# A change to a kernel

A Trainium2 kernel in raw Bass. Each change is traced through the code before it is run; then its result is given, and at the end why.

## The inputs

From the reference program:

~~~python
kernel_name = 'mk_cond_seq_d2_seqx_r4_04b5e0'
~~~

The reference program's inputs, by name, type and shape:

~~~text
x: float32 [2, 1024, 256]
cond_1024: float32 [2, 256]
mask_BxS_bk1: bool [2, 1024]
L0_cond_qkv_w: float32 [768, 256]
L0_cond_qkv_b: float32 [768]
L0_cond_proj_w: float32 [256, 256]
L0_cond_proj_b: float32 [256]
L0_cond_fc1_w: float32 [1024, 256]
L0_cond_fc1_b: float32 [1024]
L0_cond_fc2_w: float32 [256, 1024]
L0_cond_fc2_b: float32 [256]
L0_cond_ada_w: float32 [1536, 256]
L0_cond_ada_b: float32 [1536]
L1_cond_ln_g: float32 [256]
L1_cond_ln_b: float32 [256]
L1_cond_Wg: float32 [256, 256]
L1_cond_bg: float32 [256]
L1_cond_Wb: float32 [256, 256]
L1_cond_bb: float32 [256]
L1_cond_Wqkv: float32 [768, 256]
L1_cond_bqkv: float32 [768]
L1_cond_Wp: float32 [256, 256]
L1_cond_bp: float32 [256]
L1_cond_W1: float32 [1024, 256]
L1_cond_b1: float32 [1024]
L1_cond_W2: float32 [256, 1024]
L1_cond_b2: float32 [256]
~~~

## The kernel

This version passes the check below. Parts that the changes do not touch are left out, as marked.

~~~python
import math
from contextlib import ExitStack
import concourse.bass as bass
from concourse import mybir
ALU = mybir.AluOpType
ACT = mybir.ActivationFunctionType
AX = mybir.AxisListType
F32 = mybir.dt.float32
BF16 = mybir.dt.bfloat16
U8 = mybir.dt.uint8
P = 128
B, N, C = 2, 1024, 256
H, HD = 16, 16
MLP = 4 * C
TT = N // P
CC = C // P
HG = 4
GROUPS = H // HG
QW = 512
QH = N // QW
TQ = QW // P
KT = N // P
ITEMS = GROUPS * QH
FC = MLP // P
TB = 4
BW = N // TB
LAYERS = 2
UNITS = LAYERS * B
EPS = (1e-6, 1e-5)
GELU_SCALE = (2.0 / math.pi) ** 0.5
GELU_CUBE = 0.044715
MASKED = -float(2 ** 30)
PARTS_Q = (0, 0, 0, 1, 1, 2)
PARTS_K = (0, 1, 2, 0, 1, 0)
ROW_MASK = len(PARTS_Q) * HD
ROW_MAX = ROW_MASK + 1
ROWS = ROW_MAX + 3
VW = HD + 1
CW = 32
SLOTS = 3
COLS = dict(qk0=0, qk1=4, fc1=8, mod=16, lng=28, lnb=30)
NCOLS = 32
ROWV = ("v0", "v1", "proj0", "proj1", "fc2", "gate_msa", "gate_mlp", "gamma", "beta", "ln_g", "ln_b")
def schedule():
    plan = []
    def norm(u, k):
        return [[("stats", u, k, 0)], [("stats", u, k, 1)],
                *[[("xn", u, k, th)] + [("lnT", u, k, th, cc) for cc in range(CC)] for th in range(2)]]
    def before(u):
        steps = [*norm(u, 0), *[[("qk", u, j), ("qk", u, j + 1)] for j in (0, 4, 2, 6)]]
        steps[-1].append(("bias_in", u, 0))
        return steps
    def after(u):
        def half(th):
            return [[("opT", u, th, cc) for cc in range(CC)], [("proj", u, t) for t in range(4 * th, 4 * th + 4)]]
        if u >= B:
            return [*half(0), [("stats", u, 1, 0)], *half(1), [("stats", u, 1, 1)], *[[("fin", u, t)] for t in range(TT)]]
        n = norm(u, 1)
        steps = [*half(0), n[0], *half(1), *n[1:]]
        steps[-1].append(("bias_in", u, 1))
        for tb in range(TB):
            f = [[("fc1", u, tb, k)] for k in range(4)]
            g = [[("tanh", u, tb, k)] for k in range(4)]
            o = [[("gelu", u, tb, k)] for k in range(4)]
            steps += [f[0] + f[1], g[0] + g[1], o[0] + o[1] + f[2] + f[3], g[2] + g[3], o[2] + o[3],
                      [("fc2", u, tb, 0), ("fc2", u, tb, 1)]]
        return steps
    def scores_max(u, i, m):
        u, i = u + i // ITEMS, i % ITEMS
        return [("smax", u, i, m)] if u < UNITS else []
    def after_max(kind, u, i):
        u, i = u + i // ITEMS, i % ITEMS
        return [(kind, u, i)] if u < UNITS else []
    plan += [("mod",)] + [("rows", b, k) for b in range(B) for k in range(4)]
    for steps in before(0):
        plan += steps
    plan += [("load", 0, 0), ("load", 0, 1), ("load", 0, 2)]
    side = [[("v", 0, t)] for t in range(TT)] + before(1)
    for s in range(16):
        for k in range(4):
            plan += scores_max(0, s // 8, 4 * (s % 8) + k)
            if k % 2:
                plan += side.pop(0) if side else []
        if s == 7:
            plan += [("neg", 0, 0)]
        if s == 10:
            plan += [("mrow", 0, 0)]
    plan += [("neg", 0, 1)]
    for steps in side:
        plan += steps
    for u in range(UNITS):
        side = [[]] + (after(u - 1) if u > 0 else []) + (before(u + 1) if 0 < u < UNITS - 1 else [])
        for i in range(ITEMS):
            for s in range(KT):
                plan += [("st", u, i, s, 0), ("st", u, i, s, 1)]
                plan += scores_max(u, i + 2, 4 * s)
                plan += [("st", u, i, s, 2), ("st", u, i, s, 3)]
                plan += scores_max(u, i + 2, 4 * s + 1)
                if s > 0:
                    plan.append(("pv", u, i, s - 1))
                elif i > 0:
                    plan += [("pv", u, i - 1, KT - 1), ("evac", u, i - 1)]
                elif u > 0:
                    plan += [("pv", u - 1, ITEMS - 1, KT - 1), ("evac", u - 1, ITEMS - 1)]
                plan += scores_max(u, i + 2, 4 * s + 2)
                if u > 0 and i == 0 and s == 0:
                    plan.append(("v", u, KT - 1))
                if i == ITEMS - 1 and s > 0 and u + 1 < UNITS:
                    plan.append(("v", u + 1, s - 1))
                if side:
                    plan += side.pop(0)
                plan += scores_max(u, i + 2, 4 * s + 3)
                if s == 1 and u * ITEMS + i > 0:
                    plan.append(("oT", *divmod(u * ITEMS + i - 1, ITEMS)))
                if s == 2:
                    plan += after_max("mrow", u, i + 1)
                if s == 7:
                    plan += after_max("neg", u, i + 2)
                if (i, s) == (0, 1) and u > 0:
                    plan.append(("load", u, 2))
                if (i, s) == (2, 1):
                    plan.append(("load", u, 3))
                if (i, s) == (5, 3) and u + 1 < UNITS:
                    plan.append(("load", u + 1, 0))
                if (i, s) == (6, 1) and u + 1 < UNITS:
                    plan.append(("load", u + 1, 1))
        assert not side
    u = UNITS - 1
    plan += [("pv", u, ITEMS - 1, KT - 1), ("evac", u, ITEMS - 1), ("oT", u, ITEMS - 1)]
    for steps in after(u):
        plan += steps
    return plan
def taker(e):
    kind = e[0]
    if kind in ("mod", "rows", "v", "oT", "proj", "fc2"):
        return "dve"
    if kind == "qk":
        return "dve" if e[1] // B == 0 and e[2] < 4 else "act"
    if kind in ("lnT", "mrow", "opT", "fc1"):
        return "act"
    return None
def build(nc, x, cT, mask, adaT, WgT, WbT, qkvT0, qkvT1, projT0, projT1, fc1T, fc2T, cols, rows, out):
    plan = schedule()
    jobs, taken = {}, {"dve": 0, "act": 0}
    order = []
    for e in plan:
        if (w := taker(e)) is not None:
            taken[w] += 1
            jobs[e] = (len(order), w, taken[w])
            order.append(e)
    def count(kind, *before):
        n = 0
        for e in plan:
            if e[0] == kind:
                n += 1
                if e == (kind, *before):
                    return n
        raise ValueError((kind, before))
    counts = {}
# ... lines 160 to 162 left out
        counts[e] = seen[e[0]]
    scratch = nc.dram_tensor("qk_parts", (2, 2, 3, C, N), BF16, kind="Internal").ap()
    mask_rows = nc.dram_tensor("mask_rows", (3, 2, N), BF16, kind="Internal").ap()
    with ExitStack() as ctx:
        def sb(name, shape, dt=F32):
            return ctx.enter_context(nc.sbuf_tensor(name, shape, dt))
        def bank(name):
            return ctx.enter_context(nc.psum_tensor(name, [P, 512], F32))
        def sem(name):
            return ctx.enter_context(nc.semaphore(name))
# ... lines 173 to 181 left out
        qs = [sb(f"qs{i}", [P, HG, N], BF16) for i in range(SLOTS)]
        ks = [sb(f"ks{i}", [P, HG, N], BF16) for i in range(SLOTS)]
        va = sb("va", [P, KT, H, VW])
        prob = sb("prob", [P, 2, HG, QW])
        mx = sb("mx", [P, 2, HG * TQ, 2])
        negm = sb("negm", [P, 2, HG * TQ])
        mpart = sb("mpart", [P, 2, 3, HG * TQ], BF16)
        mrow = sb("mrow", [3 * HG, 2, QW], BF16)
# ... lines 190 to 192 left out
        oT = sb("oT", [P, CC, N])
# ... lines 194 to 200 left out
        col = sb("col", [P, NCOLS])
# ... lines 202 to 205 left out
        l1c = sb("l1c", [P, 4, B])
        cs = sb("cs", [P, CC, B])
        sig = sb("sig", [P, 2, CC, B])
        sc = sb("sc", [P, CC, B])
        vq = sb("vq", [P, B, N], BF16)
        idf = sb("idf", [P, P])
        idb = sb("idb", [P, P], BF16)
        wada = prob[:, :, :, :].rearrange("p a h q -> p (a h q)")[:, 0:CC * 6 * C].rearrange("p (k n) -> p k n", k=CC)
        gef = ge[:, :, :].rearrange("p f t -> p (f t)")
        wg = gef[:, 0:512].rearrange("p (k n) -> p k n", k=CC)
        wb = gef[:, 512:1024].rearrange("p (k n) -> p k n", k=CC)
        scB = gef[:, 1024:1536].rearrange("p (k b n) -> p k b n", k=CC, b=B)
        cB = gef[:, 1536:2048].rearrange("p (k b n) -> p k b n", k=CC, b=B)
        m8 = xn[:, :, :].rearrange("p t c -> p (t c)").bitcast(U8)[:, 0:B * N].rearrange("p (b n) -> p b n", b=B)
        mk8 = xn[:, :, :].rearrange("p t c -> p (t c)").bitcast(U8)[0:B, B * N:(B + 1) * N]
        mk = otok[:, :, :].rearrange("p t c -> p (t c)").bitcast(BF16)[0:3, 0:2 * N].rearrange("p (s n) -> p s n", s=2)
        A = [bank(f"A{i}") for i in range(3)]
        acc = bank("acc")
        M = [bank(f"M{i}") for i in range(2)]
        J = [bank(f"J{i}") for i in range(2)]
        s_x = [sem(f"s_x{b}") for b in range(B)]
        s_small = sem("s_small")
        s_ada = sem("s_ada")
        s_w = {n: sem(f"s_w_{n}") for n in ("qkv0", "qkv1", "proj0", "proj1", "fc1", "fc2")}
        s_id = sem("s_id")
        s_const = sem("s_const")
        s_ones = sem("s_ones")
        s_act0 = sem("s_act0")
        s_dve0 = sem("s_dve0")
        s_mask = sem("s_mask")
        s_acc = sem("s_acc")
# ... lines 237 to 246 left out
        rstd_done = sem("rstd_done")
# ... lines 248 to 253 left out
        exp_done = sem("exp_done")
        pv_done = sem("pv_done")
        acc_out = sem("acc_out")
        mx_full = sem("mx_full")
        mx_out = sem("mx_out")
        neg_done = sem("neg_done")
        mpart_done = sem("mpart_done")
# ... lines 261 to 267 left out
        block = ctx.enter_context(nc.Block())
        def slot(u, g):
            return (u * GROUPS + g) % SLOTS
        def loads(u, g):
            return (u * GROUPS + g) // SLOTS + 1
        def item(u, i):
            return u * ITEMS + i
        def wait_bank(eng, e):
            n = jobs[e][0]
            if n >= 2:
                _, w, c = jobs[order[n - 2]]
                eng.wait_ge(job_out[w], c)
            return J[n % 2]
        def job_ready(eng, e):
            eng.wait_ge(job_full, jobs[e][0] + 1)
            return J[jobs[e][0] % 2]
        def job_taken(eng, e):
            _, w, c = jobs[e]
            eng.wait_ge(job_out[w], c)
        LOADS = 2 * len(PARTS_Q) + 2
        @block.sync
        def _(sp):
            for b in range(B):
                if b == 1:
                    sp.dma_start(wada, adaT.rearrange("(k p) n -> p k n", p=P)).then_inc(s_ada, 16)
                    sp.dma_start(wg, WgT.rearrange("(k p) n -> p k n", p=P)).then_inc(s_ada, 16)
                    sp.dma_start(wb, WbT.rearrange("(k p) n -> p k n", p=P)).then_inc(s_ada, 16)
                sp.dma_start(xs[:, b * TT:(b + 1) * TT, :], x[b].rearrange("(t p) c -> p t c", p=P)).then_inc(s_x[b], 16)
            for name, dst, src, k in (("qkv0", wqkv[0], qkvT0, CC), ("proj0", wproj[0], projT0, CC), ("fc1", wfc1, fc1T, CC),
                                      ("fc2", wfc2, fc2T, FC), ("qkv1", wqkv[1], qkvT1, CC), ("proj1", wproj[1], projT1, CC)):
                sp.dma_start(dst[:, :, :], src.rearrange("(k p) n -> p k n", p=P)).then_inc(s_w[name], 16)
            def store_parts(u, j):
                n = counts[("qk", u, j)]
                sp.wait_ge(parts_done, n)
                if u >= 2 and j == 0:
                    for g in range(GROUPS):
                        sp.wait_ge(loaded[slot(u - 2, g)], 16 * LOADS * loads(u - 2, g))
                side, cc, th = j // 4, j // 2 % 2, j % 2
                dst = scratch[u % 2, side, :, cc * P:(cc + 1) * P, th * 512:(th + 1) * 512]
                sp.dma_start(dst.rearrange("r c n -> c r n"), parts[:, (n - 1) % 2, :, :]).then_inc(stored[(n - 1) % 2], 16)
            def load_group(u, g):
                s = slot(u, g)
                jn = counts[("qk", u, 5 if g < 2 else 7)]
                for k in range(2):
                    sp.wait_ge(stored[k], 16 * (jn // 2))
                n = u * GROUPS + g
                if n >= SLOTS:
                    pu, pg = divmod(n - SLOTS, GROUPS)
                    sp.wait_ge(st_full, counts[("st", pu, 2 * pg + 1, 7, 3)])
                    sp.wait_ge(mx_full, counts[("smax", pu, 2 * pg + 1, 31)])
                rows_h = slice(g * HG * HD, (g + 1) * HG * HD)
                for dst, side, which in ((qs[s], 0, PARTS_Q), (ks[s], 1, PARTS_K)):
                    for r, part in enumerate(which):
                        sp.dma_start(dst[r * HD:(r + 1) * HD, :, :],
                                     scratch[u % 2, side, part, rows_h, :].rearrange("(h d) n -> d h n", d=HD)).then_inc(loaded[s], 16)
                kind = u if u < B else 2
                for side, dst in enumerate((qs[s], ks[s])):
                    sp.dma_start(dst[ROW_MASK:ROW_MASK + 1, :, :],
                                 mask_rows[kind:kind + 1, side:side + 1, :].to_broadcast([1, HG, N])).then_inc(loaded[s], 16)
            def put_max(u, i):
                e = ("mrow", u, i)
                job_taken(sp, e)
                s, qh = slot(u, i // 2), i % 2
                k = item(u, i) % 2
                for part in range(3):
                    sp.dma_start(qs[s][ROW_MAX + part:ROW_MAX + part + 1, :, qh * QW:(qh + 1) * QW],
                                 mrow[part * HG:(part + 1) * HG, k, :]).then_inc(mrow_in[k], 16)
            sp.wait_ge(s_mask, 1)
            sp.dma_start(mask_rows, mk).then_inc(s_mrows, 16)
# ... lines 337 to 349 left out
            for k in range(4):
                sp.wait_ge(s_out[k], 16 * B * TT // 4)
        @block.tensor
        def _(pe):
            def mod():
                pe.wait_ge(s_dve0, 1)
                pe.wait_ge(s_ada, 48)
                bank_ = wait_bank(pe, ("mod",))
                chunks = [(wada, sc, m) for m in (0, 1, 2, 3, 6, 7, 8, 9)] + [(wg, cs, 0), (wg, cs, 1), (wb, cs, 0), (wb, cs, 1)]
                for n, (w, v, m) in enumerate(chunks):
                    for k in range(CC):
                        mm = pe.matmul(bank_[:, n * B:(n + 1) * B], w[:, k, m * P:(m + 1) * P], v[:, k, :],
                                       start=(k == 0), stop=(k == CC - 1))
                mm.then_inc(job_full, 1)
            def rows_(b, n):
                bank_ = wait_bank(pe, ("rows", b, n))
                w, v = ((wada[:, :, 2 * C:3 * C], scB), (wada[:, :, 5 * C:6 * C], scB), (wg, cB), (wb, cB))[n]
                for k in range(CC):
                    mm = pe.matmul(bank_[:, 0:C], v[:, k, b, :], w[:, k, :], start=(k == 0), stop=(k == CC - 1))
                mm.then_inc(job_full, 1)
            def lnT(e):
                _, u, k, th, cc = e
                bank_ = wait_bank(pe, e)
                pe.wait_ge(xn_done, 4 * counts[("xn", u, k, th)])
                for t in range(4):
                    mm = pe.transpose(bank_[:, t * P:(t + 1) * P], xn[:, t, cc * P:(cc + 1) * P], idf[:, :])
                mm.then_inc(job_full, 1)
            def qk(e):
                _, u, j = e
                side, cc, th = j // 4, j // 2 % 2, j % 2
                bank_ = wait_bank(pe, e)
                pe.wait_ge(s_w[f"qkv{u // B}"], 16)
                job_taken(pe, ("lnT", u, 0, th, CC - 1))
                for k in range(CC):
                    mm = pe.matmul(bank_[:, :], wqkv[u // B][:, k, side * C + cc * P:side * C + (cc + 1) * P],
                                   hT[:, k, th * 512:(th + 1) * 512], start=(k == 0), stop=(k == CC - 1))
                mm.then_inc(job_full, 1)
            def v(e):
                _, u, t = e
                bank_ = wait_bank(pe, e)
                for k in range(CC):
                    mm = pe.matmul(bank_[:, 0:C], hT[:, k, t * P:(t + 1) * P], wqkv[u // B][:, k, 2 * C:3 * C],
                                   start=(k == 0), stop=(k == CC - 1))
                mm.then_inc(job_full, 1)
            def smax(e):
                _, u, i, m = e
                n = counts[e]
                h, qt, kh = m // 8, m // 2 % 4, m % 2
                s, q0 = slot(u, i // 2), (i % 2) * QW + qt * P
                if m == 0:
                    pe.wait_ge(loaded[s], 16 * LOADS * loads(u, i // 2))
                if n > 2:
                    pe.wait_ge(mx_out, n - 2)
                pe.matmul(M[(n - 1) % 2][:, :], qs[s][0:ROW_MAX, h, q0:q0 + P], ks[s][0:ROW_MAX, h, kh * 512:(kh + 1) * 512],
                          start=True, stop=True).then_inc(mx_full, 1)
            def mrow_(e):
                bank_ = wait_bank(pe, e)
                k = item(e[1], e[2]) % 2
                pe.wait_ge(mpart_done, item(e[1], e[2]) + 1)
                for t in range(TQ):
                    mm = pe.matmul(bank_[0:3 * HG, t * P:(t + 1) * P],
                                   mpart[:, k, :, :].rearrange("p r (h t) -> p (r h) t", t=TQ)[:, :, t], idb[:, :],
                                   start=True, stop=True)
                mm.then_inc(job_full, 1)
            def st(e):
                _, u, i, s, h = e
                n = counts[e]
                sl, q0 = slot(u, i // 2), (i % 2) * QW
                if s == 0 and h == 0:
                    k = item(u, i)
                    pe.wait_ge(mrow_in[k % 2], 48 * (k // 2 + 1))
                if n > 3:
                    pe.wait_ge(exp_done, n - 3)
                pe.matmul(A[(n - 1) % 3][:, :], ks[sl][0:ROWS, h, s * P:(s + 1) * P], qs[sl][0:ROWS, h, q0:q0 + QW],
                          start=True, stop=True).then_inc(st_full, 1)
            def pv(e):
                _, u, i, s = e
                n = counts[e]
                pe.wait_ge(exp_done, HG * n)
                if i == 0:
                    job_taken(pe, ("v", u, s))
                if s == 0:
                    if item(u, i) > 0:
                        pe.wait_ge(acc_out, item(u, i))
                    else:
                        pe.wait_ge(s_acc, 1)
                for h in range(HG):
                    mm = pe.matmul(acc[h * CW:h * CW + VW, :], va[:, s, (i // 2) * HG + h, :], prob[:, (n - 1) % 2, h, :],
                                   start=(s == 0), stop=(s == KT - 1), skip_group_check=True)
                mm.then_inc(pv_done, 1)
            def oT_(e):
                bank_ = wait_bank(pe, e)
                n = item(e[1], e[2])
                pe.wait_ge(acc_out, n + 1)
                for t in range(TQ):
                    mm = pe.transpose(bank_[:, t * P:(t + 1) * P], oraw[:, n % 2, t * P:(t + 1) * P], idf[:, :])
                mm.then_inc(job_full, 1)
            def opT(e):
                _, u, th, cc = e
                bank_ = wait_bank(pe, e)
                job_taken(pe, ("oT", u, ITEMS - 2 + th))
                for t in range(4):
                    mm = pe.transpose(bank_[:, t * P:(t + 1) * P], otok[:, 4 * th + t, cc * P:(cc + 1) * P], idf[:, :])
                mm.then_inc(job_full, 1)
            def proj(e):
                _, u, t = e
                bank_ = wait_bank(pe, e)
                pe.wait_ge(s_w[f"proj{u // B}"], 16)
                job_taken(pe, ("opT", u, t // 4, CC - 1))
                for k in range(CC):
                    mm = pe.matmul(bank_[:, 0:C], oT[:, k, t * P:(t + 1) * P], wproj[u // B][:, k, :],
                                   start=(k == 0), stop=(k == CC - 1))
                mm.then_inc(job_full, 1)
            def fc1(e):
                _, u, tb, f2 = e
                bank_ = wait_bank(pe, e)
                pe.wait_ge(s_w["fc1"], 16)
                job_taken(pe, ("lnT", u, 1, tb // 2, CC - 1))
                for f in range(2):
                    for k in range(CC):
                        c0 = (2 * f2 + f) * P
                        mm = pe.matmul(bank_[:, f * BW:(f + 1) * BW], wfc1[:, k, c0:c0 + P], hT[:, k, tb * BW:(tb + 1) * BW],
                                       start=(k == 0), stop=(k == CC - 1))
                mm.then_inc(job_full, 1)
            def fc2(e):
                _, u, tb, t = e
                bank_ = wait_bank(pe, e)
                pe.wait_ge(s_w["fc2"], 16)
                pe.wait_ge(gelu_done, counts[("gelu", u, tb, FC // 2 - 1)])
                for f in range(FC):
                    mm = pe.matmul(bank_[:, 0:C], ge[:, f, t * P:(t + 1) * P], wfc2[:, f, :], start=(f == 0), stop=(f == FC - 1))
                mm.then_inc(job_full, 1)
            pe.wait_ge(s_id, 2)
            does = dict(lnT=lnT, qk=qk, v=v, smax=smax, mrow=mrow_, st=st, pv=pv, oT=oT_, opT=opT, proj=proj, fc1=fc1, fc2=fc2)
            for e in plan:
                if e[0] == "mod":
                    mod()
                elif e[0] == "rows":
                    rows_(e[1], e[2])
                elif e[0] in does:
                    does[e[0]](e)
        @block.scalar
        def _(act):
            act.dma_start(cs[:, :, :], cT.rearrange("(k p) b -> p k b", p=P)).then_inc(s_small, 16)
            act.dma_start(col[:, :], cols).then_inc(s_small, 16)
            act.dma_start(row[:, :, :], rows.rearrange("(o r) c -> o r c", o=1).to_broadcast([P, len(ROWV), C])).then_inc(s_small, 16)
            act.dma_start(mk8, mask).then_inc(s_small, 16)
            act.dma_start(m8, mask.rearrange("(o b) n -> o b n", o=1).to_broadcast([P, B, N])).then_inc(s_small, 16)
            act.wait_ge(s_small, 80)
            act.activation(sig[:, 0, :, :], cs[:, :, :], ACT.Exp, scale=-1.0).then_inc(s_act0, 1)
            def lnT(e):
                _, u, k, th, cc = e
                if u == 0 and k == 0:
                    act.wait_ge(s_modc, 1)
                if u < B:
                    a, b_ = modc[:, 4 * k + 2 + cc, u % B:u % B + 1], modc[:, 4 * k + cc, u % B:u % B + 1]
                else:
                    a, b_ = l1c[:, cc, u % B:u % B + 1], l1c[:, 2 + cc, u % B:u % B + 1]
                bank_ = job_ready(act, e)
                act.activation(hT[:, cc, th * 512:(th + 1) * 512], bank_[:, :], ACT.Identity, bias=b_, scale=a).then_inc(job_act, 1)
            def qk(e):
                _, u, j = e
                n = counts[e]
                side, cc = j // 4, j // 2 % 2
                c0 = COLS[f"qk{u // B}"] + 2 * side + cc
                bank_ = job_ready(act, e)
                if n > 2:
                    act.wait_ge(parts_done, n - 2)
                act.activation(qf[:, (n - 1) % 2, :], bank_[:, :], ACT.Identity, bias=col[:, c0:c0 + 1]).then_inc(job_act, 1)
            def mrow_(e):
                k = item(e[1], e[2])
                bank_ = job_ready(act, e)
                if k >= 2:
                    act.wait_ge(mrow_in[k % 2], 48 * (k // 2))
                act.activation(mrow[:, k % 2, :], bank_[0:3 * HG, :], ACT.Identity).then_inc(job_act, 1)
            def st(e):
                _, u, i, s, h = e
                n = counts[e]
                step = (n - 1) // HG
                act.wait_ge(st_full, n)
                if step >= 2:
                    act.wait_ge(pv_done, step - 1)
                act.activation(prob[:, step % 2, h, :], A[(n - 1) % 3][:, :], ACT.Exp).then_inc(exp_done, 1)
            def evac(e):
                n = item(e[1], e[2])
                act.wait_ge(pv_done, KT * (n + 1))
                if n >= 2:
                    job_taken(act, ("oT", *divmod(n - 2, ITEMS)))
                act.activation(oraw[:, n % 2, :], acc[:, :], ACT.Identity).then_inc(acc_out, 1)
            def opT(e):
                _, u, th, cc = e
                bank_ = job_ready(act, e)
                act.activation(oT[:, cc, th * 512:(th + 1) * 512], bank_[:, :], ACT.Identity).then_inc(job_act, 1)
            def fc1(e):
                _, u, tb, f2 = e
                bank_ = job_ready(act, e)
                if u == 0 and tb == 0 and f2 == 0:
                    act.wait_ge(s_rows, 1)
                if tb > 0:
                    act.wait_ge(job_full, jobs[("fc2", u, tb - 1, 1)][0] + 1)
                n = counts[e]
                if n > 2:
# ... lines 552 to 557 left out
            def tanh(e):
                n = counts[e]
                g = gi[:, (n - 1) % 2, :, :]
                act.wait_ge(cube_done, n)
                act.activation(g, g, ACT.Tanh, scale=GELU_SCALE).then_inc(tanh_done, 1)
            does = dict(lnT=lnT, mrow=mrow_, st=st, evac=evac, opT=opT, fc1=fc1, tanh=tanh)
            for e in plan:
                if e[0] in does:
                    does[e[0]](e)
                elif e[0] == "qk" and taker(e) == "act":
                    qk(e)
        @block.vector
        def _(dve):
            own = [0]
            def link(ins):
                own[0] += 1
                ins.then_inc(dve_self, 1)
                dve.wait_ge(dve_self, own[0])
            R = {n: row[:, k, :] for k, n in enumerate(ROWV)}
            dve.wait_ge(s_act0, 1)
            link(dve.tensor_scalar(sig[:, 1, :, :], sig[:, 0, :, :], 1.0, None, ALU.add))
            link(dve.reciprocal(sig[:, 0, :, :], sig[:, 1, :, :]))
            link(dve.tensor_tensor(sc[:, :, :], cs[:, :, :], sig[:, 0, :, :], ALU.mult))
            dve.tensor_copy(scB, sc[:, :, :].rearrange("p k (b o) -> p k b o", o=1).to_broadcast([P, CC, B, P]))
            dve.tensor_copy(cB, cs[:, :, :].rearrange("p k (b o) -> p k b o", o=1).to_broadcast([P, CC, B, P])).then_inc(s_dve0, 1)
            dve.memset(acc[:, :], 0.0).then_inc(s_acc, 1)
            link(dve.memset(mk[:, 0, :], 1.0))
            link(dve.memset(mk[:, 1, :], 0.0))
            dve.tensor_copy(mk[0:B, 0, :], mk8)
            dve.tensor_scalar(mk[0:B, 1, :], mk8, -1.0, -MASKED, ALU.add, ALU.mult).then_inc(s_mask, 1)
            link(dve.tensor_scalar(vq[:, :, :], m8, float(HD) ** -0.5, None, ALU.mult))
            def mod():
                bank_ = job_ready(dve, ("mod",))
                bias = col[:, COLS["mod"]:COLS["mod"] + 12].rearrange("p (n o) -> p n o", o=1).to_broadcast([P, 12, B])
                own[0] += 0
                dve.tensor_tensor(modc[:, :, :], bank_[:, 0:12 * B].rearrange("p (n b) -> p n b", b=B), bias, ALU.add).then_inc(job_dve, 1)
                dve.wait_ge(job_dve, jobs[("mod",)][2])
                link(dve.tensor_scalar(modc[:, 2:4, :], modc[:, 2:4, :], 1.0, None, ALU.add))
                link(dve.tensor_scalar(modc[:, 6:8, :], modc[:, 6:8, :], 1.0, None, ALU.add))
                for cc in range(CC):
                    g, b_ = (col[:, COLS[n] + cc:COLS[n] + cc + 1] for n in ("lng", "lnb"))
                    dve.tensor_scalar(l1c[:, cc, :], modc[:, 8 + cc, :], g, None, ALU.mult)
                    link(dve.tensor_scalar(l1c[:, 2 + cc, :], modc[:, 8 + cc, :], b_, None, ALU.mult))
                dve.tensor_tensor(l1c[:, 2:4, :], l1c[:, 2:4, :], modc[:, 10:12, :], ALU.add).then_inc(s_modc, 1)
            def rows_(b, n):
# ... lines 603 to 605 left out
                dve.tensor_tensor(gate[:, b, n, :], bank_[:, 0:C], R[name], ALU.add).then_inc(job_dve, 1)
                dve.wait_ge(job_dve, jobs[e][2])
                if n < 2:
                    link(dve.tensor_tensor(gbias[:, b, n, :], gate[:, b, n, :], R[("proj0", "fc2")[n]], ALU.mult))
                if n == 1:
                    link(dve.tensor_scalar(gate[:, b, n, :], gate[:, b, n, :], 0.5, None, ALU.mult))
                if n == 3:
# ... lines 613 to 616 left out
                    if b == B - 1:
                        dve.memset(rec[:, :, :, :], 0.0).then_inc(s_rows, 1)
            def stats(e):
                _, u, k, th = e
                b = u % B
                if k == 0 and u < B:
                    dve.wait_ge(s_x[b], 16)
                for t in range(4 * th, 4 * th + 4):
                    i = dve.bn_stats(stat[:, t, :], xs[:, b * TT + t, :])
                link(i)
                for t in range(4 * th, 4 * th + 4):
                    i = dve.bn_aggr(mv[:, t, :], stat[:, t, :])
                i.then_inc(stats_done, 1)
                dve.wait_ge(stats_done, counts[e])
            def xn_(e):
                _, u, k, th = e
                dve.wait_ge(rstd_done, counts[("stats", u, k, th)])
                n = counts[e]
                if n > 1:
                    prev = [p for p in plan[:plan.index(e)] if p[0] == "lnT"][-1]
                    dve.wait_ge(job_full, jobs[prev][0] + 1)
                if th == 0 and (before := sum(p[0] == "fin" for p in plan[:plan.index(e)])):
                    for k4 in range(4):
                        dve.wait_ge(s_out[k4], 16 * before // 4)
                for t in range(4):
                    tt = 4 * th + t
                    dve.tensor_scalar(xn[:, t, :], xs[:, (u % B) * TT + tt, :], mv[:, tt, 0:1], rstd[:, 1, tt:tt + 1],
                                      ALU.subtract, ALU.mult).then_inc(xn_done, 1)
            def qk(e):
                _, u, j = e
                n = counts[e]
                cc, th = j // 2 % 2, j % 2
                c0 = COLS["qk0"] + cc
                bank_ = job_ready(dve, e)
                if n > 2:
                    dve.wait_ge(parts_done, n - 2)
                dve.scalar_tensor_tensor(out=qf[:, (n - 1) % 2, :], in0=bank_[:, :], scalar=col[:, c0:c0 + 1],
                                         in1=vq[:, u, th * 512:(th + 1) * 512], op0=ALU.add, op1=ALU.mult).then_inc(job_dve, 1)
            def v(e):
                _, u, t = e
                bank_ = job_ready(dve, e)
                if u > 0:
                    dve.wait_ge(pv_done, counts[("pv", u - 1, ITEMS - 1, t)])
                dve.tensor_tensor(va[:, t, :, 0:HD], bank_[:, 0:C].rearrange("p (h d) -> p h d", h=H),
                                  R[f"v{u // B}"].rearrange("p (h d) -> p h d", h=H), ALU.add).then_inc(job_dve, 1)
            def smax(e):
                _, u, i, m = e
                n = counts[e]
                dve.wait_ge(mx_full, n)
                dve.tensor_reduce(mx[:, item(u, i) % 2, m // 2, m % 2:m % 2 + 1], M[(n - 1) % 2][:, :], AX.X, ALU.max).then_inc(mx_out, 1)
            def neg(e):
                k = item(e[1], e[2])
                dve.wait_ge(mx_out, counts[("smax", e[1], e[2], 31)])
                if k >= 2:
                    dve.wait_ge(mpart_done, k - 1)
                dve.tensor_reduce(negm[:, k % 2, :], mx[:, k % 2, :, :], AX.X, ALU.max, negate=True).then_inc(neg_done, 1)
                dve.wait_ge(neg_done, k + 1)
            def oT_(e):
                _, u, i = e
                k = item(u, i)
                bank_ = job_ready(dve, e)
                o = bank_[:, :].rearrange("p (t h w) -> p t h w", t=TQ, w=CW)
# ... lines 679 to 682 left out
                g, qh = i // 2, i % 2
                if i < 2 and u > 0:
                    dve.wait_ge(job_full, jobs[("opT", u - 1, i, CC - 1)][0] + 1)
                dst = otok[:, qh * TQ:(qh + 1) * TQ, g * HG * HD:(g + 1) * HG * HD].rearrange("p t (h d) -> p t h d", h=HG)
                dve.tensor_tensor(dst, o[:, :, :, 0:HD], r.rearrange("p t (h o) -> p t h o", o=1).to_broadcast([P, TQ, HG, HD]),
                                  ALU.mult).then_inc(job_dve, 1)
            def residual(e, t, k):
# ... lines 690 to 694 left out
                if u < B:
                    link(dve.tensor_tensor(tmp[:, t % 2, :], bank_[:, 0:C], gate[:, u % B, k, :], ALU.mult))
                    dve.tensor_tensor(xt, tmp[:, t % 2, :], xt, ALU.add).then_inc(job_dve, 1)
                else:
                    dve.tensor_tensor(xt, bank_[:, 0:C], xt, ALU.add).then_inc(job_dve, 1)
                if t % 4 == 3:
                    dve.wait_ge(job_dve, jobs[e][2])
            def gelu(e):
                _, u, tb, f2 = e
                n = counts[e]
                dve.wait_ge(tanh_done, n)
                y = ge[:, 2 * f2:2 * f2 + 2, :]
                dve.scalar_tensor_tensor(out=y, in0=gi[:, (n - 1) % 2, :, :], scalar=1.0, in1=y, op0=ALU.add,
                                         op1=ALU.mult).then_inc(gelu_done, 1)
            def fin(e):
                _, u, t = e
                b = u % B
                k = t % 4
                n = counts[e]
                if t == 0:
                    dve.wait_ge(rstd_done, counts[("stats", u, 1, 1)])
                if n > 4:
                    dve.wait_ge(s_out[k], 16 * ((n - 1) // 4))
                    dve.wait_ge(fin_x, n - 4)
                link(dve.tensor_scalar(xn[:, k, :], xs[:, b * TT + t, :], mv[:, t, 0:1], rstd[:, 1, t:t + 1], ALU.subtract, ALU.mult))
                link(dve.tensor_tensor(xn[:, k, :], xn[:, k, :], gate[:, b, 2, :], ALU.mult))
                link(dve.tensor_tensor(xn[:, k, :], xn[:, k, :], gate[:, b, 3, :], ALU.add))
                dve.tensor_tensor(xn[:, k, :], xn[:, k, :], xs[:, b * TT + t, :], ALU.add).then_inc(fin_x, 1)
            does = dict(stats=stats, xn=xn_, v=v, smax=smax, neg=neg, oT=oT_, fin=fin, gelu=gelu)
            for e in plan:
                if e[0] == "mod":
                    mod()
                elif e[0] == "rows":
                    rows_(e[1], e[2])
                elif e[0] == "proj":
                    residual(e, e[2], 0)
                elif e[0] == "fc2":
                    residual(e, 2 * e[2] + e[3], 1)
                elif e[0] == "qk" and taker(e) == "dve":
                    qk(e)
                elif e[0] in does:
                    does[e[0]](e)
        @block.gpsimd
        def _(pool):
            own = [0]
            def link(ins):
                own[0] += 1
                ins.then_inc(pool_self, 1)
                pool.wait_ge(pool_self, own[0])
# ... lines 744 to 749 left out
            for s in range(SLOTS):
                pool.memset(ks[s][ROW_MASK:ROWS, :, :], 1.0).then_inc(s_ones, 1)
                pool.wait_ge(s_ones, s + 1)
            pool.memset(power[:, :], -0.5).then_inc(s_const, 1)
            link(pool.memset(va[:, :, :, HD:VW], 1.0))
            def stats(e):
                _, u, k, th = e
                ts = slice(4 * th, 4 * th + 4)
                pool.wait_ge(stats_done, counts[e])
                pool.wait_ge(s_const, 1)
                readers = [p for p in plan[:plan.index(e)] if p[0] == "fin" or p[0] == "xn" and p[3] == th]
                if readers and readers[-1][0] == "xn":
                    pool.wait_ge(xn_done, 4 * counts[readers[-1]])
                elif readers:
                    pool.wait_ge(fin_x, counts[readers[-1]])
                link(pool.tensor_scalar(rstd[:, 0, ts], mv[:, ts, 1], EPS[u // B], 1.0, ALU.add, ALU.mult))
                pool.tensor_tensor(rstd[:, 1, ts], rstd[:, 0, ts], power[:, ts], ALU.pow).then_inc(rstd_done, 1)
            def qk(e):
                n = counts[e]
                k = (n - 1) % 2
                job_taken(pool, e)
                if n > 2:
                    pool.wait_ge(stored[k], 16 * ((n - 1) // 2))
                f = qf[:, k, :]
                link(pool.tensor_scalar(parts[:, k, 0, :], f, 1.0, 0.0, ALU.mult, ALU.add))
                link(pool.tensor_tensor(f, f, parts[:, k, 0, :], ALU.subtract))
                link(pool.tensor_scalar(parts[:, k, 1, :], f, 1.0, 0.0, ALU.mult, ALU.add))
                pool.tensor_tensor(parts[:, k, 2, :], f, parts[:, k, 1, :], ALU.subtract).then_inc(parts_done, 1)
            def neg(e):
                n = item(e[1], e[2])
                k = n % 2
                pool.wait_ge(neg_done, n + 1)
                if n >= 2:
                    pool.wait_ge(job_full, jobs[("mrow", *divmod(n - 2, ITEMS))][0] + 1)
                f = negm[:, k, :]
                link(pool.tensor_scalar(mpart[:, k, 0, :], f, 1.0, 0.0, ALU.mult, ALU.add))
                link(pool.tensor_tensor(f, f, mpart[:, k, 0, :], ALU.subtract))
                link(pool.tensor_scalar(mpart[:, k, 1, :], f, 1.0, 0.0, ALU.mult, ALU.add))
                pool.tensor_tensor(mpart[:, k, 2, :], f, mpart[:, k, 1, :], ALU.subtract).then_inc(mpart_done, 1)
            def bias_in(e):
                _, u, k = e
                pool.wait_ge(xn_done, 4 * counts[("xn", u, k, 1)])
                if u == 0 and k == 0:
                    pool.wait_ge(s_rows, 1)
                bias = gbias[:, u % B, k, :] if u < B else row[:, ROWV.index("proj1"), :]
                for t in range(TT):
                    xt = xs[:, (u % B) * TT + t, :]
                    i = pool.tensor_tensor(xt, xt, bias, ALU.add)
                i.then_inc(biased, 1)
            def fc1(e):
                _, u, tb, f2 = e
                n = counts[e]
                g = gi[:, (n - 1) % 2, :, :]
                job_taken(pool, e)
                link(pool.tensor_scalar(g, g, GELU_CUBE, 1.0, ALU.mult, ALU.add))
                pool.tensor_tensor(g, g, ge[:, 2 * f2:2 * f2 + 2, :], ALU.mult).then_inc(cube_done, 1)
# ... lines 806 to 809 left out
def kernel(**inputs):
# ... lines 811 to 814 left out
    def t(w):
        return np.ascontiguousarray(w.T)
    def chunks(v):
        return v.reshape(-1, P).T
# ... lines 819 to 821 left out
    cols = np.concatenate([
        chunks(b0[:2 * C]), chunks(b1[:2 * C]), chunks(a["L0_cond_fc1_b"]),
        chunks(ada[0]), chunks(ada[1]), chunks(ada[3]), chunks(ada[4]), chunks(a["L1_cond_bg"]), chunks(a["L1_cond_bb"]),
        chunks(a["L1_cond_ln_g"]), chunks(a["L1_cond_ln_b"])], axis=1)
    rows = np.stack([b0[2 * C:], b1[2 * C:], a["L0_cond_proj_b"], a["L1_cond_bp"], a["L0_cond_fc2_b"], ada[2], ada[5],
                     a["L1_cond_bg"], a["L1_cond_bb"], a["L1_cond_ln_g"], a["L1_cond_ln_b"]])
# ... lines 828 to 835 left out
    args = [nc.dram_tensor(n, v.shape, mybir.dt.from_np(v.dtype), kind="ExternalInput").ap() for n, v in arrays.items()]
    args.append(nc.dram_tensor("out_0", (B, N, C), F32, kind="ExternalOutput").ap())
# ... lines 838 to 841 left out
~~~

## The check

Each version is built for the chip and then run in the instruction-level simulator with its race detector on. The run must end, and the outputs must be finite and agree with the reference within bounds. A version can fail by a data race, a semaphore race, a deadlock, NaN or inf, wrong values, a read of memory that it has not written, or a refusal by the build. The simulator fills memory that was never written with NaN and refuses most reads of bytes that still belong to an earlier tile.

## Change 1, to the kernel above

~~~diff
--- before.py
+++ after.py
@@ -1,3 +1,4 @@
+import itertools
 import math
 from contextlib import ExitStack
 import concourse.bass as bass
@@ -21,6 +22,7 @@
 TQ = QW // P
 KT = N // P
 ITEMS = GROUPS * QH
+STEPS = ITEMS * KT
 FC = MLP // P
 TB = 4
 BW = N // TB
@@ -35,6 +37,8 @@
 ROW_MASK = len(PARTS_Q) * HD
 ROW_MAX = ROW_MASK + 1
 ROWS = ROW_MAX + 3
+NA, NM, NJ = 2, 3, 2
+LEAD = 12
 VW = HD + 1
 CW = 32
 SLOTS = 3
@@ -54,7 +58,7 @@
         def half(th):
             return [[("opT", u, th, cc) for cc in range(CC)], [("proj", u, t) for t in range(4 * th, 4 * th + 4)]]
         if u >= B:
-            return [*half(0), [("stats", u, 1, 0)], *half(1), [("stats", u, 1, 1)], *[[("fin", u, t)] for t in range(TT)]]
+            return [x for th in range(2) for x in (*half(th), [("stats", u, 1, th)] + [("fin", u, t) for t in range(4 * th, 4 * th + 4)])]
         n = norm(u, 1)
         steps = [*half(0), n[0], *half(1), *n[1:]]
         steps[-1].append(("bias_in", u, 1))
@@ -65,69 +69,70 @@
             steps += [f[0] + f[1], g[0] + g[1], o[0] + o[1] + f[2] + f[3], g[2] + g[3], o[2] + o[3],
                       [("fc2", u, tb, 0), ("fc2", u, tb, 1)]]
         return steps
-    def scores_max(u, i, m):
-        u, i = u + i // ITEMS, i % ITEMS
-        return [("smax", u, i, m)] if u < UNITS else []
-    def after_max(kind, u, i):
-        u, i = u + i // ITEMS, i % ITEMS
-        return [(kind, u, i)] if u < UNITS else []
-    plan += [("mod",)] + [("rows", b, k) for b in range(B) for k in range(4)]
-    for steps in before(0):
+    def maxima(step, k):
+        u, i, m = step // STEPS, step // KT % ITEMS, 4 * (step % KT) + k
+        if u >= UNITS:
+            return []
+        return [("smax", u, i, m)] + ([("neg", u, i)] if m == 4 * KT - 1 else [])
+    def max_rows(step):
+        u, i = step // STEPS, step // KT % ITEMS
+        return [("mrow", u, i)] if step % KT == KT - 1 and u < UNITS else []
+    plan += [("mod",)]
+    first = before(0)
+    for steps in first[:6]:
         plan += steps
-    plan += [("load", 0, 0), ("load", 0, 1), ("load", 0, 2)]
-    side = [[("v", 0, t)] for t in range(TT)] + before(1)
-    for s in range(16):
+    plan.append(("load", 0, 0))
+    side = first[6:] + [[("load", 0, 1)]] + [[("rows", b, k) for k in range(4)] for b in range(B)]
+    side += [[("v", 0, t), ("v", 0, t + 1)] for t in range(0, TT, 2)] + [[("load", 0, 2)]]
+    side = side[:5] + [x for pair in itertools.zip_longest(side[5:], before(1), fillvalue=[]) for x in pair]
+    for step in range(LEAD):
         for k in range(4):
-            plan += scores_max(0, s // 8, 4 * (s % 8) + k)
+            plan += maxima(step, k)
             if k % 2:
                 plan += side.pop(0) if side else []
-        if s == 7:
-            plan += [("neg", 0, 0)]
-        if s == 10:
-            plan += [("mrow", 0, 0)]
-    plan += [("neg", 0, 1)]
+        plan += max_rows(step - 2)
     for steps in side:
         plan += steps
     for u in range(UNITS):
-        side = [[]] + (after(u - 1) if u > 0 else []) + (before(u + 1) if 0 < u < UNITS - 1 else [])
+        last = u == UNITS - 1
+        side = [[], []] + (after(u - 1) if u > 0 else []) + (before(u + 1) if 0 < u < UNITS - 1 else [])
+        if last:
+            end = after(u)
+            side += [[]] * (7 * KT + 2 - len(side)) + end[:3]
         for i in range(ITEMS):
             for s in range(KT):
-                plan += [("st", u, i, s, 0), ("st", u, i, s, 1)]
-                plan += scores_max(u, i + 2, 4 * s)
-                plan += [("st", u, i, s, 2), ("st", u, i, s, 3)]
-                plan += scores_max(u, i + 2, 4 * s + 1)
-                if s > 0:
-                    plan.append(("pv", u, i, s - 1))
-                elif i > 0:
-                    plan += [("pv", u, i - 1, KT - 1), ("evac", u, i - 1)]
-                elif u > 0:
-                    plan += [("pv", u - 1, ITEMS - 1, KT - 1), ("evac", u - 1, ITEMS - 1)]
-                plan += scores_max(u, i + 2, 4 * s + 2)
-                if u > 0 and i == 0 and s == 0:
-                    plan.append(("v", u, KT - 1))
-                if i == ITEMS - 1 and s > 0 and u + 1 < UNITS:
-                    plan.append(("v", u + 1, s - 1))
-                if side:
-                    plan += side.pop(0)
-                plan += scores_max(u, i + 2, 4 * s + 3)
+                step = u * STEPS + i * KT + s + LEAD
+                extra = list(side.pop(0)) if side else []
+                if i == ITEMS - 1 and s > 0 and not last:
+                    extra.append(("v", u + 1, s - 1))
+                if i == 0 and s == 0 and u > 0:
+                    extra.append(("v", u, KT - 1))
                 if s == 1 and u * ITEMS + i > 0:
-                    plan.append(("oT", *divmod(u * ITEMS + i - 1, ITEMS)))
-                if s == 2:
-                    plan += after_max("mrow", u, i + 1)
-                if s == 7:
-                    plan += after_max("neg", u, i + 2)
+                    extra.append(("oT", *divmod(u * ITEMS + i - 1, ITEMS)))
+                extra += max_rows(step - 2)
+                for k in range(4):
+                    plan += [("st", u, i, s, k)] + maxima(step, k)
+                    if len(extra) > 2:
+                        plan += extra[:len(extra) // 4]
+                        extra = extra[len(extra) // 4:]
+                if u + i + s > 0:
+                    n = u * STEPS + i * KT + s - 1
+                    pu, pi, ps = n // STEPS, n // KT % ITEMS, n % KT
+                    plan.append(("pv", pu, pi, ps))
+                    if ps == KT - 1:
+                        plan.append(("evac", pu, pi))
+                plan += extra
                 if (i, s) == (0, 1) and u > 0:
                     plan.append(("load", u, 2))
                 if (i, s) == (2, 1):
                     plan.append(("load", u, 3))
-                if (i, s) == (5, 3) and u + 1 < UNITS:
+                if (i, s) == (4, 7 if u else 1) and not last:
                     plan.append(("load", u + 1, 0))
-                if (i, s) == (6, 1) and u + 1 < UNITS:
+                if (i, s) == (6, 1) and not last:
                     plan.append(("load", u + 1, 1))
-        assert not side
-    u = UNITS - 1
+        assert not side, len(side)
     plan += [("pv", u, ITEMS - 1, KT - 1), ("evac", u, ITEMS - 1), ("oT", u, ITEMS - 1)]
-    for steps in after(u):
+    for steps in end[3:]:
         plan += steps
     return plan
 def taker(e):
@@ -219,11 +224,12 @@
         m8 = xn[:, :, :].rearrange("p t c -> p (t c)").bitcast(U8)[:, 0:B * N].rearrange("p (b n) -> p b n", b=B)
         mk8 = xn[:, :, :].rearrange("p t c -> p (t c)").bitcast(U8)[0:B, B * N:(B + 1) * N]
         mk = otok[:, :, :].rearrange("p t c -> p (t c)").bitcast(BF16)[0:3, 0:2 * N].rearrange("p (s n) -> p s n", s=2)
-        A = [bank(f"A{i}") for i in range(3)]
+        A = [bank(f"A{i}") for i in range(NA)]
         acc = bank("acc")
-        M = [bank(f"M{i}") for i in range(2)]
-        J = [bank(f"J{i}") for i in range(2)]
+        M = [bank(f"M{i}") for i in range(NM)]
+        J = [bank(f"J{i}") for i in range(NJ)]
         s_x = [sem(f"s_x{b}") for b in range(B)]
+        s_cond = sem("s_cond")
         s_small = sem("s_small")
         s_ada = sem("s_ada")
         s_w = {n: sem(f"s_w_{n}") for n in ("qkv0", "qkv1", "proj0", "proj1", "fc1", "fc2")}
@@ -274,13 +280,13 @@
             return u * ITEMS + i
         def wait_bank(eng, e):
             n = jobs[e][0]
-            if n >= 2:
-                _, w, c = jobs[order[n - 2]]
+            if n >= NJ:
+                _, w, c = jobs[order[n - NJ]]
                 eng.wait_ge(job_out[w], c)
-            return J[n % 2]
+            return J[n % NJ]
         def job_ready(eng, e):
             eng.wait_ge(job_full, jobs[e][0] + 1)
-            return J[jobs[e][0] % 2]
+            return J[jobs[e][0] % NJ]
         def job_taken(eng, e):
             _, w, c = jobs[e]
             eng.wait_ge(job_out[w], c)
@@ -288,7 +294,7 @@
         @block.sync
         def _(sp):
             for b in range(B):
-                if b == 1:
+                if b == 0:
                     sp.dma_start(wada, adaT.rearrange("(k p) n -> p k n", p=P)).then_inc(s_ada, 16)
                     sp.dma_start(wg, WgT.rearrange("(k p) n -> p k n", p=P)).then_inc(s_ada, 16)
                     sp.dma_start(wb, WbT.rearrange("(k p) n -> p k n", p=P)).then_inc(s_ada, 16)
@@ -398,9 +404,9 @@
                 s, q0 = slot(u, i // 2), (i % 2) * QW + qt * P
                 if m == 0:
                     pe.wait_ge(loaded[s], 16 * LOADS * loads(u, i // 2))
-                if n > 2:
-                    pe.wait_ge(mx_out, n - 2)
-                pe.matmul(M[(n - 1) % 2][:, :], qs[s][0:ROW_MAX, h, q0:q0 + P], ks[s][0:ROW_MAX, h, kh * 512:(kh + 1) * 512],
+                if n > NM:
+                    pe.wait_ge(mx_out, n - NM)
+                pe.matmul(M[(n - 1) % NM][:, :], qs[s][0:ROW_MAX, h, q0:q0 + P], ks[s][0:ROW_MAX, h, kh * 512:(kh + 1) * 512],
                           start=True, stop=True).then_inc(mx_full, 1)
             def mrow_(e):
                 bank_ = wait_bank(pe, e)
@@ -418,9 +424,9 @@
                 if s == 0 and h == 0:
                     k = item(u, i)
                     pe.wait_ge(mrow_in[k % 2], 48 * (k // 2 + 1))
-                if n > 3:
-                    pe.wait_ge(exp_done, n - 3)
-                pe.matmul(A[(n - 1) % 3][:, :], ks[sl][0:ROWS, h, s * P:(s + 1) * P], qs[sl][0:ROWS, h, q0:q0 + QW],
+                if n > NA:
+                    pe.wait_ge(exp_done, n - NA)
+                pe.matmul(A[(n - 1) % NA][:, :], ks[sl][0:ROWS, h, s * P:(s + 1) * P], qs[sl][0:ROWS, h, q0:q0 + QW],
                           start=True, stop=True).then_inc(st_full, 1)
             def pv(e):
                 _, u, i, s = e
@@ -490,12 +496,12 @@
                     does[e[0]](e)
         @block.scalar
         def _(act):
-            act.dma_start(cs[:, :, :], cT.rearrange("(k p) b -> p k b", p=P)).then_inc(s_small, 16)
-            act.dma_start(col[:, :], cols).then_inc(s_small, 16)
+            act.dma_start(cs[:, :, :], cT.rearrange("(k p) b -> p k b", p=P)).then_inc(s_cond, 16)
+            act.dma_start(col[:, :], cols).then_inc(s_cond, 16)
             act.dma_start(row[:, :, :], rows.rearrange("(o r) c -> o r c", o=1).to_broadcast([P, len(ROWV), C])).then_inc(s_small, 16)
             act.dma_start(mk8, mask).then_inc(s_small, 16)
             act.dma_start(m8, mask.rearrange("(o b) n -> o b n", o=1).to_broadcast([P, B, N])).then_inc(s_small, 16)
-            act.wait_ge(s_small, 80)
+            act.wait_ge(s_cond, 32)
             act.activation(sig[:, 0, :, :], cs[:, :, :], ACT.Exp, scale=-1.0).then_inc(s_act0, 1)
             def lnT(e):
                 _, u, k, th, cc = e
@@ -529,7 +535,7 @@
                 act.wait_ge(st_full, n)
                 if step >= 2:
                     act.wait_ge(pv_done, step - 1)
-                act.activation(prob[:, step % 2, h, :], A[(n - 1) % 3][:, :], ACT.Exp).then_inc(exp_done, 1)
+                act.activation(prob[:, step % 2, h, :], A[(n - 1) % NA][:, :], ACT.Exp).then_inc(exp_done, 1)
             def evac(e):
                 n = item(e[1], e[2])
                 act.wait_ge(pv_done, KT * (n + 1))
@@ -580,6 +586,7 @@
             link(dve.tensor_tensor(sc[:, :, :], cs[:, :, :], sig[:, 0, :, :], ALU.mult))
             dve.tensor_copy(scB, sc[:, :, :].rearrange("p k (b o) -> p k b o", o=1).to_broadcast([P, CC, B, P]))
             dve.tensor_copy(cB, cs[:, :, :].rearrange("p k (b o) -> p k b o", o=1).to_broadcast([P, CC, B, P])).then_inc(s_dve0, 1)
+            dve.wait_ge(s_small, 48)
             dve.memset(acc[:, :], 0.0).then_inc(s_acc, 1)
             link(dve.memset(mk[:, 0, :], 1.0))
             link(dve.memset(mk[:, 1, :], 0.0))
@@ -663,7 +670,7 @@
                 _, u, i, m = e
                 n = counts[e]
                 dve.wait_ge(mx_full, n)
-                dve.tensor_reduce(mx[:, item(u, i) % 2, m // 2, m % 2:m % 2 + 1], M[(n - 1) % 2][:, :], AX.X, ALU.max).then_inc(mx_out, 1)
+                dve.tensor_reduce(mx[:, item(u, i) % 2, m // 2, m % 2:m % 2 + 1], M[(n - 1) % NM][:, :], AX.X, ALU.max).then_inc(mx_out, 1)
             def neg(e):
                 k = item(e[1], e[2])
                 dve.wait_ge(mx_out, counts[("smax", e[1], e[2], 31)])
@@ -711,8 +718,8 @@
                 b = u % B
                 k = t % 4
                 n = counts[e]
-                if t == 0:
-                    dve.wait_ge(rstd_done, counts[("stats", u, 1, 1)])
+                if t % 4 == 0:
+                    dve.wait_ge(rstd_done, counts[("stats", u, 1, t // 4)])
                 if n > 4:
                     dve.wait_ge(s_out[k], 16 * ((n - 1) // 4))
                     dve.wait_ge(fin_x, n - 4)
~~~

### Trace

1. Diff hunks in order.
 - `itertools` import; `STEPS`=64, `NA, NM, NJ = 2, 3, 2`, `LEAD = 12`.
 - `after(u>=B)`: stats and `fin` split per half (`xn`, `mv`, `rstd`).
 - The plan is rebuilt: `maxima`, `max_rows`, a 12-step lead, late `rows`, `extra` splitting, moved `load`s, `end[:3]` pulled into the last item.
 - Banks A 3→2, M 2→3, J 2; matching waits and moduli.
 - New `s_cond` (cs, col); `s_small` now has row, mk8, m8; ACT waits `s_cond` 32, DVE waits `s_small` 48.
 - SP issues wada/wg/wb before x[0].
 - `fin` waits `rstd_done` at t=0 and t=4.

2. PSUM: 2+1+3+2 = 8 banks of 2 KiB, which is all there are. A: PE writes `A[(n-1) % NA]` after `exp_done >= n-2`, and ACT reads the same index. M: `mx_out >= n-3`, index modulo 3 on both sides. J is unchanged. The counts agree.

3. Are cs, col, row, mk8 and m8 landed before their reads? `s_cond` gets 2×16, and ACT waits for 32, the full total. DVE reads cs after `s_act0`, which follows that wait. The first DVE reads of mk8, m8 and row come after `dve.wait_ge(s_small, 48)`, 3×16. The Trainium skill's DMA page says only the full count means the data landed; both waits ask for the full count. Pool's reads of row or gbias follow `s_rows`, which DVE raises after its wait. m8 lies in xn, and the linked `vq` write ends before `xn_` writes there.

4. Lead plan. `first` has 8 steps; `first[:6]` holds stats, xn/lnT and qk 0,1,4,5. `load(0,0)` wants jn = counts[qk 0,5] = 4, so stored >= 32 on each. Those four stores are earlier in the plan, and rows 0:64 of scratch lie in cc=0. The side list is qk2,3; qk6,7+bias_in; load(0,1); rows b0; rows b1; then pairs. Its length is 5+16 = 21 and the lead pops 24, so nothing is lost.

5. Can Pool hang in `bias_in(0,0)` on `s_rows`, now that rows follow it? Rows b1 is popped at step 2, k=1. Before it DVE needs qk counts 5 and 6 (parts_done 3, 4) and smax of item 0, needing slot 0's load. ACT's counts 7 and 8 need parts_done 5 and 6. Pool finishes all eight parts before `bias_in`, and neg first appears at step 7. No cycle forms.

6. Do late rows read overwritten wada, which aliases prob? The first `st` is after the whole lead. ACT writes prob after `st_full`, and the TensorE page states matmuls complete in program order, so rows' reads are over. In ge, ACT's fc1 waits `s_rows`.

7. hT with v(0,t) and before(1) interleaved: v01, stats, v23, stats, v45, xn+lnT(1,0,0), v67, xn+lnT(1,0,1). lnT th=0 writes columns 0:512, last read by qk and v0..v3, already passed on PE. v4..v7 read 512:1024, and all come before lnT th=1. ACT writes only after `job_ready`, so PE is past those reads. The halves are disjoint exactly where they need to be.

8. smax/neg/mrow timing. The lead covers steps 0..11, the main loop starts at 12. neg of item i+1 falls at s=3, `max_rows(step-2)` at s=5, and st of i+1 waits `mrow_in` 48*(k//2+1) afterwards. mrow(0,0) comes at lead step 9. mx has two buffers: smax of item k+2 follows neg(k) on DVE, which waits `neg_done`. mpart and mrow keep their back waits.

9. Loads. (u,2) at (0,1) replaces group (u-1,3): its last st is done in plan. (u,3) at (2,1) replaces group 0. (u+1,0) replaces group 1, items 2,3, at i=4. (u+1,1) replaces group 2 at (6,1). First uses by smax: (u+1,0) at i=6,s=4; (u+1,1) at next i=0,s=4; group 2 at i=2,s=4; group 3 at i=4,s=4. All follow their loads.
 For u=1 the side list is 2+32+8 = 42. qk(2,4),(2,5) sit at index 39 = (4,7), and `plan += extra` precedes the load there. Would the load wait for a store that SP issues later? No: jn = 20, its store is just before. u=2 is alike; u=0 has everything in the lead.

10. pv against v: v(u+1,s-1) waits for pv(u,7,s-1). If `extra` were split before pv, DVE could block smax and hold PE. At i=7 for u<3 the side is empty, so extra has v plus oT (s=1) or mrow (s=5), at most 2; `len(extra) > 2` is false. v therefore follows pv. At (0,0), v(u,7) also follows pv(u-1,7,7), and pv(u,0,7) comes later.

11. acc/oT: evac(item-1) is at s=0, oT at s=1. opT(u-1,0) at side index 2 follows both final oTs; oT(u,0) at step 9 waits its job_full, oT(u,1) at 17 waits opT th=1 at index 5. pv at s=0 of an item waits `acc_out`.

12. Last unit: 8 + 50 + 3 = 61 pops of 64. opT(3,0) is at (7,2), after oT(3,6) at (7,1); it reads only tokens of qh=0, so item 7 is not needed. `end[3:]` follows oT(3,7).

13. fin and stats. `fin(2,0..3)` now precede stats(2,1,1). fin reads mv/rstd 0:4; stats writes 4:8. Pool's readers[-1] for stats(2,1,1) becomes fin(2,3), no longer xn(3,0,1). Is the xn read of rstd 4:8 still ordered? Pool itself waited for it in `bias_in(3,0)` through `xn_done`. fin's xn writes for n<=4 follow job_ready of proj(2,..), after PE's lnT(3) transposes. Later ones wait `s_out[k]` and `fin_x`; n-1 and t agree modulo 4.
 The waits at t=0 and t=4 match stats th 0 and 1, and the final SP wait is 16*16//4 = 64, four stores per k.

14. Parts of rows_, residual, oT_ and fc1, and the SP dispatch loop, are not printed; their names still exist. `s_small` reaches only 48 now; every printed wait on it is consistent.

15. Every traced wait points backwards in the shared plan, except Pool's on `s_rows`. The riskiest new access is lnT(1,0,0) writing hT while v(0,6..7) is pending; `th * 512:(th + 1) * 512` and `job_ready` close it. Next is Pool's wait on `s_rows`, closed by step 5. The forecast is a pass.

Verdict before the run: it passes the check (chance of passing: 87 in 100).

### Result

The version read memory that it had not written, or went out of bounds.

~~~text
RuntimeError: Attempt to read data for sbuf tensor mpart (id: 25) accessed memory that's uninitialized
~~~

## Trying a fix

The message names a read of `mpart` bytes that nothing had written. Pool's `neg` is the only printed writer of `mpart`, and TensorE's `mrow_` reads it across engines. The added lead loop calls `max_rows(step - 2)` from `step` 0. At `step` 1 the argument is -1: `-1 % KT` is 7, equal to `KT - 1`; `-1 // STEPS` is -1, below `UNITS`; `-1 // KT % ITEMS` is 7. So `("mrow", -1, 7)` enters the plan before any `neg`. Its `item` is -1, so `mrow_` waits for `mpart_done` of at least 0, which holds at once, and reads half 1 of `mpart`. The added line in `max_rows` that tests only `u < UNITS` sets this off. A repair must drop steps before the first. The helper is the right place, since it already drops those past the end and both callers use it.

~~~diff
--- before.py
+++ after.py
@@ -77,5 +77,5 @@
     def max_rows(step):
         u, i = step // STEPS, step // KT % ITEMS
-        return [("mrow", u, i)] if step % KT == KT - 1 and u < UNITS else []
+        return [("mrow", u, i)] if step % KT == KT - 1 and 0 <= u < UNITS else []
     plan += [("mod",)]
     first = before(0)
~~~

With `0 <= u` the first row job is `("mrow", 0, 0)` at lead step 9, after `neg` of item 0 at step 7, and it waits for `mpart_done` of 1. Later items keep that distance. One job leaves `order`, which shifts the bank parity of later jobs, but `jobs`, `taken` and the waits are all derived from the plan. No storage changes. The main risk is a second fault behind this early stop, perhaps one resting on left-out lines. Chance of passing: 86 in 100.

The patched version passed the check.

The run confirms the cause: with `0 <= u` in `max_rows`, the same check passes, and no second fault showed behind the first. The patched version was not run on a chip. The patch cures the fault by dropping one event that belongs to no unit. It adds no wait and gives up no overlap and no part of the change. `maxima` has no lower bound either, but its printed callers pass no negative step, so nothing there needs mending.

## Why change 1 failed

The rule is that memory must be written before a matmul like the one in `mrow_` reads it, and a wait orders a read after its writer only if the count it asks for includes that writer's increment or a later one that covers the writer. It comes from the checker and its message; the indices come from the code. Before the change the plan wrote `("mrow", 0, 0)` by hand and otherwise used `i + 1`, so no index was negative.

A chip would likely be harmed (not run). If SP serves this event through `put_max`, as real `mrow` events need, `mrow_in[1]` gains a stray 48. The odd items' `st` waits then pass one round early, ahead of their own max rows. That dispatch is not printed.

The trace in hindsight. Step 8 failed. It checked "mrow(0,0) comes at lead step 9" and the steady `max_rows(step-2)` at s=5, but never ran the lead's first two trips. It took for granted that a call with `step - 2` below zero adds nothing.

Step 4 counted the lead's side pops and left out the events that `max_rows` adds. Step 15's claim that every traced wait points backwards was no protection, because a wait for 0 orders nothing. The bank count in step 2 and the load positions in step 9 hold, and the patched version leaves both as they were.

To carry over. When a schedule generator takes a shifted index such as `step - 2`, evaluate it on the first trips with Python's floor `//` and `%`; if only the upper end is bounded, look for an event with a negative unit, and work out what its waits then ask for: a wait for 0 holds at once.
